# A change to a kernel

A Trainium2 kernel in raw Bass. Each change is traced through the code before it is run; then its result is given, and at the end why.

## The inputs

From the reference program:

~~~python
kernel_name = 'mk_gnn_resnorm_d1_gnn_r64_c692fb'
_drawn_inputs = setup_inputs
def setup_inputs(seed: int=0):
    np.random.seed(seed)
    _w = jnp.asarray
    def _rec_inputs():
        import jax
        import jax.numpy as jnp
        _gk = jax.random.key(seed)
        x = -0.000202 + 1 * jax.random.normal(jax.random.fold_in(_gk, 1), (50000, 64), jnp.float32)
        src = jax.random.randint(jax.random.fold_in(_gk, 2), (25000,), 0, 50000, jnp.int32)
        dst = jnp.minimum((50000 * jax.random.uniform(jax.random.fold_in(_gk, 3), (25000,)) ** 2.0).astype(jnp.int32), 49999)
        _o = jnp.argsort(dst, stable=True)
        src = src[_o]
        dst = dst[_o]
        edge_attr_64 = -6.74381e-05 + 0.999835 * jax.random.normal(jax.random.fold_in(_gk, 12), (25000, 64), jnp.float32)
        edge_type_10 = jax.random.randint(jax.random.fold_in(_gk, 13), (25000,), 0, 10, jnp.int32)
        return (x, src, dst, edge_attr_64, edge_type_10)
    x, src, dst, edge_attr_64, edge_type_10 = _rec_inputs()
    def _L0_gnn_setup():
        import jax, jax.numpy as jnp
        import numpy as np
        NEG_SLOPE = 0.01
        N_NODES = 100000
        N_EDGES = 1250000
        N_REL = 10
        D = 64
        key = jax.random.key(seed)
        ks = jax.random.split(key, 8)
        return {'nfeat': jax.random.normal(ks[0], (N_NODES, D), dtype=jnp.float32), 'efeat': jax.random.normal(ks[1], (N_EDGES, D), dtype=jnp.float32), 'relation_weight': jax.random.normal(ks[2], (N_REL, D, D), dtype=jnp.float32) * (1.0 / np.sqrt(D)), 'res_fc_w': jax.random.normal(ks[3], (D, D), dtype=jnp.float32) * (1.0 / np.sqrt(D)), 'res_fc2_w': jax.random.normal(ks[4], (D, D), dtype=jnp.float32) * (1.0 / np.sqrt(D)), 'src': jax.random.randint(ks[5], (N_EDGES,), 0, N_NODES, dtype=jnp.int32), 'dst': jnp.sort(jax.random.randint(ks[6], (N_EDGES,), 0, N_NODES, dtype=jnp.int32)), 'etype': jax.random.randint(ks[7], (N_EDGES,), 0, N_REL, dtype=jnp.int32)}
    _L0_gnn_all = _L0_gnn_setup()
    _L0_gnn_in = {k: v for k, v in _L0_gnn_all.items() if k in ('relation_weight', 'res_fc_w', 'res_fc2_w')}
    del _L0_gnn_all
    return {'x': x, 'src': src, 'dst': dst, 'edge_attr_64': edge_attr_64, 'edge_type_10': edge_type_10, 'L0_gnn_relation_weight': _L0_gnn_in['relation_weight'], 'L0_gnn_res_fc_w': _L0_gnn_in['res_fc_w'], 'L0_gnn_res_fc2_w': _L0_gnn_in['res_fc2_w']}
def setup_inputs(seed=0):
    import zlib
    import numpy as np
    out = dict(_drawn_inputs(seed))
    spreads = {}
    factors = {}
    for name, (base, spread) in spreads.items():
        noise = np.random.default_rng([zlib.crc32(name.encode()), seed]).standard_normal(out[name].shape)
        drawn = base * np.exp(spread * noise) if base else spread * noise
        out[name] = jnp.asarray(drawn.astype(out[name].dtype))
    for name, factor in factors.items():
        out[name] = (out[name] * factor).astype(out[name].dtype)
    return out
~~~

## The kernel

This version passes the check below. Parts that the changes do not touch are left out, as marked.

~~~python
from contextlib import ExitStack
import concourse.bass as bass
from concourse import mybir
ALU = mybir.AluOpType
ACT = mybir.ActivationFunctionType
AX = mybir.AxisListType
F32 = mybir.dt.float32
I32 = mybir.dt.int32
U8 = mybir.dt.uint8
P = 128
DMA = 16
COLS = 8
QUAD = 4
# ... lines 14 to 18 left out
RX = 13
RT = 2
RM = 4
RE = 3
RS = 4
RI = 4
# ... lines 25 to 28 left out
def wait(eng, sem, value):
    if value > 0:
        eng.wait_ge(sem, value)
def gnn_resnorm(nc, x, src, dst, eattr, etype, relw, resw, resw2, out):
    N, D = x.shape
    E = src.shape[0]
    R = relw.shape[0]
    T = -(-E // P)
    NS = -(-T // COLS)
# ... lines 38 to 45 left out
    def cols(s):
        return min(COLS, T - s * COLS)
    def groups(s):
        return cols(s) // QUAD
    G_BEFORE = [0]
    for s in range(NS):
        G_BEFORE.append(G_BEFORE[-1] + groups(s))
    Q_BEFORE = [2 * n for n in G_BEFORE]
    C_BEFORE = [QUAD * n for n in G_BEFORE]
    def tiles(s):
        return [d for d in range(3 * s + 3, 3 * s + 6) if 0 <= d < ND]
    LAST = NS + 3
    TR_DENSE, TR_PAIR, tr_uses = {}, {}, 0
    for s in range(-1, LAST + 1):
        for d in tiles(s)[0:1]:
            TR_DENSE[d], tr_uses = tr_uses, tr_uses + 1
        if 0 <= s - 2 < NS:
            for g in range(groups(s - 2)):
# ... lines 64 to 69 stand in the diff
    def columns(s):
        return [(j, side) for side in range(2) for j in range(cols(s)) if not (s in ROW_BLOCKS and (j, side) == (cols(s) - 1, 1))]
    E_NEED, e_count = [], [0] * RE
    for s in range(NS):
        e_count[s % RE] += (3 if s * COLS < LASTC else 2) * DMA
        E_NEED.append(e_count[s % RE])
    hist = nc.dram_tensor("hist", [P * T, D], F32).ap()
    typ_d = nc.dram_tensor("typ_d", [T, P], F32).ap()
    with ExitStack() as ctx:
        def sb(name, shape, dt=F32):
            return ctx.enter_context(nc.sbuf_tensor(name, shape, dt))
        def ps(name, shape):
            return ctx.enter_context(nc.psum_tensor(name, shape, F32))
        def sem(name):
            return ctx.enter_context(nc.semaphore(name))
        def sems(name, n):
            return [sem(f"{name}{i}") for i in range(n)]
        ident = sb("ident", [P, P])
        before = sb("before", [P, P])
        ones2 = sb("ones2", [P, 2])
        eps_t = sb("eps_t", [P, 1])
        w_rel = sb("w_rel", [P, R, D])
# ... lines 92 to 94 left out
        ends_i = sb("ends_i", [P, 2, T], I32)
        next_i = sb("next_i", [P, 2], I32)
        type_i = sb("type_i", [P, T], I32)
        type_f = sb("type_f", [P, T])
        type_T = sb("type_T", [P, 2, P])
        dst_f0 = sb("dst_f0", [P, T + 1])
        dst_f = sb("dst_f", [P, T + 1])
        same = sb("same", [P, T])
        start = sb("start", [P, T])
        row_i = sb("row_i", [P, T], I32)
        inf_f = sb("inf_f", [P, T + 1])
        sel = sb("sel", [P, T])
        scr = sb("scr", [P, T])
        m_all = sb("m_all", [P, T + 1])
        s_all = sb("s_all", [P, T + 1])
# ... lines 110 to 119 stand in the diff
        prod = sb("prod", [P, 512])
        wx = sb("wx", [P, COLS, D])
        delta = sb("delta", [P, 2, 2, COLS])
        wd = sb("wd", [P, 2, 2, COLS])
        rs = sb("rs", [P, 2, COLS])
        x_in = sb("x_in", [P, RI, 512])
        dT = sb("dT", [P, 2, 512])
        rd = sb("rd", [P, 2, 512])
        sqd = sb("sqd", [P, 2, 512])
        zd = sb("zd", [P, RZ, 512])
        zsd = sb("zsd", [P, DR])
        o_t = sb("o_t", [P, RO, 512])
        ssq = sb("ssq", [P, 2, 4, COLS])
# ... lines 133 to 148 left out
        xT_ps = ps("xT_ps", [P, COLS * P])
        t_ps = ps("t_ps", [P, 512])
        h_ps = ps("h_ps", [P, 512])
        tr_ps = ps("tr_ps", [P, 512])
        y_ps = ps("y_ps", [P, 1024])
        s_ps = ps("s_ps", [P, 512])
        YQ = 256
        consts, ident_done, before_done, pbase_done = sem("consts"), sem("ident_done"), sem("before_done"), sem("pbase_done")
        src_in, dst_in, far_set, type_in, next_in, w_in = sem("src_in"), sem("dst_in"), sem("far_set"), sem("type_in"), sem("next_in"), sem("w_in")
        next_set, resT, typeT_done, typeT_out, typ_saved = (
            sem("next_set"), sem("resT"), sem("typeT_done"), sem("typeT_out"), sem("typ_saved"))
        dst_cast, dst_masked, last_done, setup_w, setup_t, setup_d, setup_m = (
            sem("dst_cast"), sem("dst_masked"), sem("last_done"), sem("setup_w"), sem("setup_t"), sem("setup_d"), sem("setup_m"))
# ... lines 162 to 167 stand in the diff
        hist_stored = sems("hist_stored", RS)
        o_stored = sems("o_stored", RO)
        scattered = sems("scattered", RW)
        xT_done, masked, quad_done, eadd_done = sem("xT_done"), sem("masked"), sem("quad_done"), sem("eadd_done")
        tanh_done, prod_done, att_done, max_done = sem("tanh_done"), sem("prod_done"), sem("att_done"), sem("max_done")
        sub_done, delta_done, exp_done, wx_done = sem("sub_done"), sem("delta_done"), sem("exp_done"), sem("wx_done")
        chain_done, den_done, frec_done = sem("chain_done"), sem("den_done"), sem("frec_done")
        tr_in, tr_out, y_done, relu_done = sem("tr_in"), sem("tr_out"), sem("y_done"), sem("relu_done")
        zadd_done, zsum_done, zmid_done, dsq_done, dred_done = (
            sem("zadd_done"), sem("zsum_done"), sem("zmid_done"), sem("dsq_done"), sem("dred_done"))
        sqrt_done, rec_done, dmul_done = sem("sqrt_done"), sem("rec_done"), sem("dmul_done")
        h_done, uw_done, y12_done, pf_done = sem("h_done"), sem("uw_done"), sem("y12_done"), sem("pf_done")
        l_done, z1_done, z2_done, fsum_done, fsub_done = sem("l_done"), sem("z1_done"), sem("z2_done"), sem("fsum_done"), sem("fsub_done")
        fsq_done, red2_done, fmul_done, xfix_done = sem("fsq_done"), sem("red2_done"), sem("fmul_done"), sem("xfix_done")
        fx_pe, fx_v, fx_act, end_in, fix_out = sem("fx_pe"), sem("fx_v"), sem("fx_act"), sem("end_in"), sem("fix_out")
# ... lines 183 to 193 left out
        def pe_marks():
# ... lines 195 to 198 left out
            for s in range(-1, LAST + 1):
                main, e, f, d = 0 <= s < NS, s - 1, s - 2, tiles(s)
# ... lines 201 to 207 left out
                def quads(first, last):
                    if main:
                        for r in range(first, last):
                            mark(quad_done, s * R + r + 1, 16)
# ... lines 212 to 215 left out
                if main:
                    mark(eadd_done, s + 1, 2 * cols(s))
                if 0 <= e < NS:
                    mark(att_done, e + 1, 2 * cols(e))
# ... lines 220 to 239 left out
                if 0 <= s + 1 < NS:
                    mark(xT_done, s + 2, 2 * cols(s + 1))
# ... lines 242 to 245 left out
        def _(sp):
            def table(dram, tile, done):
                rows = dram[0:(P - 1) * T].rearrange("(p c) -> p c", c=T)
                sp.dma_start(tile[0:A0, 0:T], rows[0:A0, :]).then_inc(done, DMA)
                sp.dma_start(tile[A0:P - 1, 0:T], rows[A0:P - 1, :]).then_inc(done, DMA)
                sp.dma_start(tile[P - 1:P, 0:LASTC], dram[(P - 1) * T:E].rearrange("(a c) -> a c", a=1)).then_inc(done, DMA)
                sp.dma_start(tile[P - 1:P, LASTC:T], dram[0:T - LASTC].rearrange("(a c) -> a c", a=1)).then_inc(done, DMA)
            table(src, ends_i[:, 0, :], src_in)
            table(dst, ends_i[:, 1, :], dst_in)
            def load_x(d):
                if not 0 <= d < ND:
                    return
                if d >= RI:
                    sp.wait_ge(tr_in, TR_DENSE[d - RI] + 1)
                for a, b in x_parts(d):
                    sp.dma_start(x_in[a:b, d % RI, :], x[d * DB + a * DR:d * DB + b * DR, :].rearrange("(p j) f -> p (j f)", j=DR)
                                 ).then_inc(x_loaded[d % RI], DMA)
            def store_o(d):
                sp.wait_ge(dmul_done, d + 1)
                for a, b in x_parts(d):
                    sp.dma_start(out[d * DB + a * DR:d * DB + b * DR, :].rearrange("(p j) f -> p (j f)", j=DR), o_t[a:b, d % RO, :]
                                 ).then_inc(o_stored[d % RO], DMA)
            load_x(0)
            for n, w in enumerate([resw, resw, resw2]):
                sp.dma_start(res_rows[:, n * D:(n + 1) * D], w[:, :]).then_inc(w_in, DMA)
            table(etype, type_i[:, :], type_in)
            for h in range(2):
                sp.dma_start(w_rel[h * D:(h + 1) * D, :, :], relw.rearrange("r i o -> i r o")).then_inc(w_in, DMA)
            heads = dst[T:(P - 1) * T].rearrange("(p c) -> p c", c=T)
            sp.wait_ge(next_set, 1)
            sp.dma_start(next_i[0:P - 2, :], heads[:, 0:2]).then_inc(next_in, DMA)
            sp.dma_start(next_i[P - 2:P - 1, :], dst[(P - 1) * T:(P - 1) * T + 2].rearrange("(a c) -> a c", a=1)).then_inc(next_in, DMA)
# ... lines 278 to 284 stand in the diff
                             ).then_inc(typ_in[s % RT], DMA)
            edge_rows = eattr[0:(P - 1) * T, :].rearrange("(p c) f -> p c f", c=T)
            edge_last = eattr[(P - 1) * T:E, :].rearrange("(a c) f -> a c f", a=1)
            def load_e(s):
                if not 0 <= s < NS:
                    return
                wait(sp, eadd_done, s - RE + 1)
                c0, n = s * COLS, cols(s)
                n2 = min(n, LASTC - c0)
                done = e_in[s % RE]
                sp.dma_start(ea[0:A0, s % RE, 0:n, :], edge_rows[0:A0, c0:c0 + n, :]).then_inc(done, DMA)
                sp.dma_start(ea[A0:P - 1, s % RE, 0:n, :], edge_rows[A0:P - 1, c0:c0 + n, :]).then_inc(done, DMA)
                if n2 > 0:
                    sp.dma_start(ea[P - 1:P, s % RE, 0:n2, :], edge_last[:, c0:c0 + n2, :]).then_inc(done, DMA)
            def store_hist(e):
                sp.wait_ge(chain_done, C_BEFORE[e + 1])
                sp.dma_start(hist.rearrange("(p c) f -> p c f", c=T)[:, e * COLS:e * COLS + cols(e), :],
                             es[:, e % RS, 0:cols(e), :]).then_inc(hist_stored[e % RS], DMA)
            x_bytes = x.rearrange("n f -> (n f)").bitcast(U8)
            ROW = D * 4
# ... lines 305 to 313 stand in the diff
                    return
                s, j = ROW_BLOCKS[k], cols(ROW_BLOCKS[k]) - 1
                if part == 0:
                    sp.wait_ge(at_done, 1)
# ... lines 318 to 324 stand in the diff
                                 x_bytes[bass.DynSlice(at, ROW)].rearrange("(a c) -> a c", a=1)).then_inc(rows_in[k], DMA)
            load_x(1)
            load_x(2)
            load_e(0)
            sp.wait_ge(typeT_out, 2)
            sp.dma_start(typ_d[0:P, :], type_T[:, 0, :]).then_inc(typ_saved, DMA)
            sp.dma_start(typ_d[P:T, :], type_T[0:T - P, 1, :]).then_inc(typ_saved, DMA)
            sp.wait_ge(typ_saved, 2 * DMA)
            load_typ(0)
            load_x(3)
            load_e(1)
            for k in range(len(ROW_BLOCKS)):
                load_ids(k)
# ... lines 338 to 357 left out
        def _(pool):
# ... lines 359 to 366 left out
            (marks, ends), at = pe_marks(), [-1]
            def pace(n, scattered_blocks):
                step_end = ends[min(NS - 1, RW + 4 + scattered_blocks)]
                need = [k for k, (_, _, work) in enumerate(marks) if work <= min(n * PACE - LEAD if n < G_MOVES[NS] else n * PACE_OUT - LEAD_OUT, step_end)]
                if need and need[-1] > at[0]:
                    at[0] = need[-1]
                    pool.wait_ge(marks[at[0]][0], marks[at[0]][1])
            def gather(s):
                wait(pool, z2_done, s - RX + 1)
# ... lines 376 to 387 left out
            pool.affine_select(dst_f[:, :], dst_f[:, :], [[-1, T + 1]], ALU.is_ge, float(FAR),
# ... lines 389 to 395 left out
            def scatter(s):
                pool.wait_ge(fmul_done, s + 1)
                for j in range(cols(s)):
# ... lines 399 to 418 left out
            for k in range(RW):
                pool.wait_ge(scattered[k], sum(cols(s) for s in range(k, NS, RW)) * DMA)
            pool.wait_ge(fix_out, DMA)
        @block.tensor
        def _(pe):
            pe.wait_ge(ident_done, 1)
            pe.wait_ge(w_in, 5 * DMA)
            pe.transpose(s_ps[:, 0:D], res_rows[:, 0:2 * D], ident[0:D, 0:D])
            pe.transpose(s_ps[:, D:2 * D], res_rows[:, D:3 * D], ident[0:D, 0:D]).then_inc(resT, 1)
            pe.wait_ge(setup_t, 2 if T % COLS else 1)
            pe.transpose(y_ps[:, 0:P], type_f[:, 0:P], ident[:, :])
            pe.transpose(y_ps[0:T - P, P:2 * P], type_f[:, P:T], ident[:, :]).then_inc(typeT_done, 1)
            pe.wait_ge(dst_cast, 2)
            pe.matmul(y_ps[:, 512:512 + P], dst_f0[:, T - 1:T].to_broadcast([P, P]), ident[:, :],
                      start=True, stop=True).then_inc(last_done, 1)
            pe.wait_ge(setup_w, 7)
            def turn_in(s):
# ... lines 436 to 442 stand in the diff
                    mm = pe.transpose(xT_ps[:, k * P:(k + 1) * P], xsd[:, s % RX, j, :, :].rearrange("p a f -> p (a f)"),
                                      ident[:, :])
                mm.then_inc(xT_done, 1)
            def scores(e):
                pe.wait_ge(prod_done, e + 1)
                wait(pe, delta_done, e)
                if e >= 2:
                    pe.wait_ge(pf_done, Q_BEFORE[e - 1])
                half = cols(e) // 2
                b = (e % 2) * COLS
                for i in range(half):
                    mm = pe.matmul(s_ps[:, b + 2 * i:b + 2 * i + 2], prod[:, i * P:(i + 1) * P], ones2[:, :],
                                   start=True, stop=True)
                mm.then_inc(att_done, 1)
            def add_edges(s):
                pe.wait_ge(e_in[s % RE], E_NEED[s])
                wait(pe, tanh_done, s)
                half = cols(s) // 2
                for i in range(half):
# ... lines 462 to 478 stand in the diff
                wait(pe, tr_out, TR_DENSE[d])
                for j in range(4):
                    mm = pe.transpose(tr_ps[:, j * P:(j + 1) * P], x_in[:, d % RI, j * P:(j + 1) * P], ident[:, :])
                mm.then_inc(tr_in, 1)
            def dense_y(d):
                pe.wait_ge(tr_out, TR_DENSE[d] + 1)
                wait(pe, zadd_done, d)
                for j in range(4):
                    mm = pe.matmul(y_ps[:, j * 2 * P:(j + 1) * 2 * P], dT[:, d % 2, j * P:(j + 1) * P],
                                   bd_cat.rearrange("p k f -> p (k f)"), start=True, stop=True)
                mm.then_inc(y_done, 1)
            def pair_turn(f, g):
                pe.wait_ge(uw_done, f + 1)
                wait(pe, tr_out, TR_PAIR[f, g])
                for j in range(QUAD):
                    mm = pe.transpose(tr_ps[:, j * P:(j + 1) * P], uw[:, g * QUAD + j, :, :].rearrange("p k f -> p (k f)"),
                                      ident[:, :])
                mm.then_inc(tr_in, 1)
            def pair_y(f, q):
                pe.wait_ge(tr_out, TR_PAIR[f, q // 2] + 1)
                wait(pe, pf_done, Q_BEFORE[f] + q)
                wait(pe, delta_done, min(f + 2, NS))
                for j in range(2):
                    k = (q % 2) * 2 + j
                    mm = pe.matmul(s_ps[:, YQ + j * P:YQ + (j + 1) * P], uwT[:, q // 2, k * P:(k + 1) * P], bd_both[:, :],
                                   start=True, stop=True)
# ... lines 505 to 510 stand in the diff
                quarters = 2 * groups(f) if 0 <= f < NS else 0
                if D0 is not None:
                    dense_turn(D0)
                if main:
                    add_edges(s)
                if 0 <= e < NS:
                    scores(e)
                if D0 is not None:
                    dense_y(D0)
                if main:
                    quad(s, 0)
                if main:
                    quad(s, 1)
                if main:
                    quad(s, 2)
                if main:
                    quad(s, 3)
                if quarters > 0:
                    pair_turn(f, 0)
                if main:
                    quad(s, 4)
                if quarters > 2:
                    pair_turn(f, 1)
                if main:
                    quad(s, 5)
# ... lines 536 to 538 left out
                    dense_turn(D1)
                if main:
                    quad(s, 6)
                if quarters > 1:
                    pair_y(f, 1)
                if D1 is not None:
                    dense_y(D1)
                if main:
                    quad(s, 7)
                if quarters > 2:
                    pair_y(f, 2)
                if D2 is not None:
                    dense_turn(D2)
                if main:
# ... lines 553 to 559 stand in the diff
                    pair_y(f, 3)
                if s == NS + 1:
                    pe.wait_ge(fx_v, 8)
                    pe.transpose(xT_ps[:, 512:512 + P], msk[:, :], ident[:, :]).then_inc(fx_pe, 1)
                    pe.wait_ge(fx_v, 9)
                    pe.wait_ge(chain_done, T)
                    pe.wait_ge(den_done, NS)
                    pe.matmul(xT_ps[:, 0:D], off[:, :], es[:, (NS - 1) % RS, cols(NS - 1) - 1, :], start=True, stop=True)
                    pe.matmul(xT_ps[:, D:D + 1], off[:, :], s_all[:, T:T + 1], start=True, stop=True).then_inc(fx_pe, 1)
                if D2 is not None:
                    dense_y(D2)
                if s == NS + 2:
                    pe.wait_ge(fx_v, 15)
                    pe.transpose(xT_ps[:, 512:512 + P], before[:, :], ident[:, :]).then_inc(fx_pe, 1)
                    pe.wait_ge(fx_act, 3)
                    pe.matmul(xT_ps[:, 0:P], msk[:, :], bd_both[:, :], start=True, stop=True).then_inc(fx_pe, 1)
                if main:
                    quad(s, 9)
                if 0 <= s + 1 < NS:
                    turn_in(s + 1)
        @block.scalar
        def _(act):
            def tanh(e):
                n = cols(e) // 2 * P
# ... lines 584 to 589 stand in the diff
                act.copy(dT[:, d % 2, :], tr_ps[:, :]).then_inc(tr_out, 1)
            def dense_relu(d):
                act.wait_ge(y_done, d + 1)
                wait(act, zadd_done, d - 1)
                act.activation(rd[:, d % 2, :].rearrange("p (j f) -> p j f", j=4),
                               y_ps.rearrange("p (j k f) -> p j k f", j=4, k=2)[:, :, 0, :], ACT.Relu,
                               scale=1.0 - SLOPE).then_inc(relu_done, 1)
            def dense_square(d):
                act.wait_ge(zmid_done, d + 1)
                wait(act, dred_done, d - 1)
                act.activation(sqd[:, d % 2, :], zd[:, d % RZ, :], ACT.Square).then_inc(dsq_done, 1)
            def dense_norm(d):
                s = d // 3
                act.wait_ge(rec_done, s + 1)
                wait(act, o_stored[d % RO], d // RO * DMA)
# ... lines 605 to 608 left out
            def weights(e):
                act.wait_ge(delta_done, e + 1)
                wait(act, den_done, e - 1)
                act.activation(wd[:, e % 2, :, 0:cols(e)], delta[:, e % 2, :, 0:cols(e)], ACT.Exp).then_inc(exp_done, 1)
            def weigh(e, g):
                act.wait_ge(exp_done, e + 1)
                wait(act, chain_done, C_BEFORE[e])
# ... lines 616 to 618 left out
            def heads(f, g):
                act.wait_ge(frec_done, f + 1)
                wait(act, uw_done, f)
# ... lines 622 to 624 left out
            def pair_copy(f, g):
# ... lines 626 to 628 left out
                act.copy(uwT[:, g, :], tr_ps[:, :]).then_inc(tr_out, 1)
            def pair_out(f, q):
                act.wait_ge(y12_done, Q_BEFORE[f] + q + 1)
                wait(act, z1_done, f)
                act.copy(l12[:, 2 * q:2 * q + 2, :, :],
                         s_ps[:, YQ:YQ + 2 * P].rearrange("p (j k f) -> p j k f", j=2, k=2)).then_inc(pf_done, 1)
            def roots(s):
                wait(act, dred_done, min(ND, 3 * s + 3))
                wait(act, red2_done, min(NS, s - 3))
                wait(act, rec_done, s - 1)
                act.activation(sd[:, s % 2, :, :], ssq[:, s % 2, :, :], ACT.Sqrt, scale=1.0 / D, bias=eps_t[:, 0:1]).then_inc(sqrt_done, 1)
                act.activation(fix[:, 15:16], eps_t[:, 0:1], ACT.Exp)
            def final_square(f):
                act.wait_ge(fsub_done, f + 1)
                wait(act, red2_done, f)
                act.activation(sqf[:, 0:cols(f), :], zcf[:, f % 2, 0:cols(f), :], ACT.Square).then_inc(fsq_done, 1)
            def final_out(f, s):
                act.wait_ge(rec_done, s + 1)
                if f >= RW:
                    act.wait_ge(scattered[f % RW], sum(cols(n) for n in range(f % RW, f, RW)) * DMA)
                for j in range(cols(f)):
                    ins = act.activation(out_r[:, f % RW, j, :], zcf[:, f % 2, j, :], ACT.Copy, scale=rstd[:, s % 2, 3, j:j + 1])
                ins.then_inc(fmul_done, 1)
            act.wait_ge(setup_m, 2)
            for s in range(-1, LAST + 1):
                e, f, l, o = s - 1, s - 2, s - 3, s - 4
                D0, D1, D2 = (n if n in tiles(s) else None for n in (3 * s + 3, 3 * s + 4, 3 * s + 5))
                DP = 3 * s + 2 if 3 * s + 2 in tiles(s - 1) else None
                quarters, done = 2 * groups(f) if 0 <= f < NS else 0, tiles(s - 1)
                if 0 <= e < NS:
                    tanh(e)
                if s == 0:
                    act.wait_ge(xT_done, 1)
                    act.copy(xfix[:, :], xsd[:, 0, 0, 1, :]).then_inc(xfix_done, 1)
                if D0 is not None:
                    dense_copy(D0)
                if 0 <= f < NS:
                    for g in range(groups(f)):
                        heads(f, g)
                for n in tiles(s - 2)[2:3]:
# ... lines 669 to 674 stand in the diff
                if DP is not None:
                    dense_square(DP)
                if 0 <= o - 1 < NS and s <= NS:
                    final_out(o - 1, s - 1)
                if quarters > 0:
                    pair_copy(f, 0)
                if 0 <= e < NS and groups(e) > 1:
                    weigh(e, 1)
                if quarters > 2:
                    pair_copy(f, 1)
                if s >= 0:
                    roots(s)
                if quarters > 0:
# ... lines 688 to 714 left out
                if s == NS + 2:
                    act.wait_ge(fx_pe, 4)
                    act.copy(msk[:, :], xT_ps[:, 512:512 + P]).then_inc(fx_act, 1)
                    act.wait_ge(fx_pe, 5)
                    act.copy(off[:, :], xT_ps[:, 0:P]).then_inc(fx_act, 1)
# ... lines 720 to 729 left out
        def _(v):
# ... lines 731 to 743 left out
            v.memset(inf_f[:, T:T + 1], 0.0)
            v.wait_ge(setup_m, 1)
            v.memset(ones2[0:D, 0:1], 1.0)
            v.memset(ones2[D:P, 1:2], 1.0).then_inc(setup_m, 1)
            v.wait_ge(type_in, 4 * DMA)
            for c0, s_n, half in [(0, T // COLS, COLS // 2), (T // COLS * COLS, 1, T % COLS // 2)]:
                if half:
                    c1 = c0 + s_n * 2 * half
                    v.tensor_copy(type_f[:, c0:c1].rearrange("p (s h i) -> p s i h", h=2, i=half),
                                  type_i[:, c0:c1].rearrange("p (s i h) -> p s i h", h=2, i=half)).then_inc(setup_t, 1)
            v.wait_ge(resT, 1)
            v.wait_ge(setup_w, 2)
            for h in range(2):
# ... lines 757 to 762 stand in the diff
            v.tensor_copy(type_T[:, 0, :], y_ps[:, 0:P]).then_inc(typeT_out, 1)
            v.tensor_copy(type_T[0:T - P, 1, :], y_ps[0:T - P, P:2 * P]).then_inc(typeT_out, 1)
            v.wait_ge(dst_in, 4 * DMA)
            v.wait_ge(next_in, 2 * DMA)
            v.tensor_copy(dst_f0[:, 0:T], ends_i[:, 1, :]).then_inc(dst_cast, 1)
            v.tensor_copy(dst_f0[:, T:T + 1], next_i[:, 0:1]).then_inc(dst_cast, 1)
            def masks_of_ends():
                v.wait_ge(last_done, 1)
                v.wait_ge(before_done, 1)
                v.wait_ge(dst_cast, 2)
                v.scalar_tensor_tensor(msk[:, :], y_ps[:, 512:512 + P], dst_f0[:, 0:1], before[:, :], ALU.is_equal, ALU.mult).then_inc(setup_m, 1)
                v.wait_ge(setup_m, 3)
                v.tensor_scalar(off[:, :], msk[:, :], -1.0, NONE, ALU.add, ALU.mult).then_inc(setup_m, 1)
            def tables():
# ... lines 777 to 782 left out
                v.tensor_scalar(start[:, 1:T], same[:, 0:T - 1], -1.0, BIG, ALU.add, ALU.mult).then_inc(setup_d, 1)
            def rows():
                v.wait_ge(setup_d, 2)
                v.tensor_tensor(scr[:, :], same[:, :], inf_f[:, 0:T], ALU.add).then_inc(setup_d, 1)
                v.tensor_tensor(sel[:, :], inf_f[:, 0:T], same[:, :], ALU.mult).then_inc(setup_d, 1)
                v.wait_ge(setup_d, 5)
                v.scalar_tensor_tensor(row_i[:, :], scr[:, :], float(FAR), dst_f[:, 0:T], ALU.mult, ALU.add)
                v.tensor_reduce(fix[:, 0:1], sel[:, :], AX.X, ALU.add)
                v.tensor_reduce(fix[:, 1:2], inf_f[:, 0:T], AX.X, ALU.add).then_inc(setup_d, 1)
                v.wait_ge(setup_d, 6)
                v.tensor_tensor(fix[:, 2:3], fix[:, 0:1], fix[:, 1:2], ALU.subtract).then_inc(setup_d, 1)
                v.tensor_tensor(sel[:, :], inf_f[:, 0:T], inf_f[:, 1:T + 1], ALU.subtract)
                v.wait_ge(pbase_done, 1)
                v.tensor_tensor(fix_i[:, 0:1], fix[:, 1:2], pbase[:, :], ALU.add)
                v.wait_ge(setup_d, 7)
                v.tensor_scalar(fix[:, 3:4], fix[:, 2:3], 1.0, float(FAR), ALU.add, ALU.mult).then_inc(setup_d, 1)
                v.wait_ge(setup_d, 8)
                v.tensor_tensor(fix_i[:, 1:2], fix[:, 3:4], dst_f[:, 0:1], ALU.add).then_inc(setup_d, 1)
            def mask(s, r):
                n = cols(s) * P
# ... lines 803 to 810 stand in the diff
                v.wait_ge(tanh_done, e + 1)
                wait(v, att_done, e)
                v.tensor_tensor(prod[:, 0:n], t_ps[:, 0:n], g_t[:, 0:n], ALU.mult).then_inc(prod_done, 1)
            def score_max(e):
                c, n = e * COLS, cols(e)
                b = (e % 2) * COLS
                v.wait_ge(att_done, e + 1)
                if e == 0:
                    v.wait_ge(setup_d, 3)
                wait(v, max_done, e)
                v.tensor_tensor_scan(m_all[:, c + 1:c + 1 + n], start[:, c:c + n], s_ps[:, b:b + n],
                                     m_all[:, c:c + 1], ALU.add, ALU.max).then_inc(max_done, 1)
            def differences(e):
                c, n = e * COLS, cols(e)
                b = (e % 2) * COLS
                v.wait_ge(max_done, e + 1)
                wait(v, exp_done, e - 1)
                v.tensor_tensor(delta[:, e % 2, 1, 0:n], m_all[:, c:c + n], m_all[:, c + 1:c + 1 + n], ALU.subtract).then_inc(sub_done, 1)
                v.tensor_tensor(delta[:, e % 2, 0, 0:n], s_ps[:, b:b + n], m_all[:, c + 1:c + 1 + n], ALU.subtract)
            def restarts(e):
                c, n = e * COLS, cols(e)
                v.wait_ge(sub_done, e + 1)
                v.tensor_tensor(delta[:, e % 2, 1, 0:n], delta[:, e % 2, 1, 0:n], start[:, c:c + n], ALU.add).then_inc(delta_done, 1)
            def sum_one(e, j):
                if j >= cols(e):
# ... lines 836 to 838 left out
                wait(v, chain_done, c)
# ... lines 840 to 843 left out
                v.scalar_tensor_tensor(es[:, e % RS, j, :], old, wd[:, e % 2, 1, j:j + 1], wx[:, j, :],
                                       ALU.mult, ALU.add).then_inc(chain_done, 1)
            def sums(e):
                c, n = e * COLS, cols(e)
                v.wait_ge(exp_done, e + 1)
                wait(v, den_done, e)
                v.tensor_tensor_scan(s_all[:, c + 1:c + 1 + n], wd[:, e % 2, 1, 0:n], wd[:, e % 2, 0, 0:n],
                                     s_all[:, c:c + 1], ALU.mult, ALU.add).then_inc(den_done, 1)
            def inverse(e):
                c, n = e * COLS, cols(e)
# ... lines 854 to 857 left out
            def dense_add(d):
                v.wait_ge(relu_done, d + 1)
                wait(v, dmul_done, d - RZ + 1)
# ... lines 861 to 865 left out
            def dense_centre(d):
                v.wait_ge(zsum_done, d + 1)
                z = zd[:, d % RZ, :].rearrange("p (j f) -> p j f", f=D)
                v.scalar_tensor_tensor(z, zsd[:, :].unsqueeze(2).to_broadcast([P, DR, D]), -1.0 / D, z, ALU.mult, ALU.add).then_inc(zmid_done, 1)
            def dense_sum(d):
                v.wait_ge(dsq_done, d + 1)
                wait(v, sqrt_done, d // 3 - 1)
                v.tensor_reduce(ssq[:, d // 3 % 2, d % 3, :], sqd[:, d % 2, :].rearrange("p (j f) -> p j f", f=D), AX.X,
                                ALU.add).then_inc(dred_done, 1)
            def inverse_roots(s):
                v.wait_ge(sqrt_done, s + 1)
                wait(v, fmul_done, s - 5)
                wait(v, dmul_done, min(ND, 3 * (s - 1)))
                v.reciprocal(rstd[:, s % 2, :, :], sd[:, s % 2, :, :]).then_inc(rec_done, 1)
            def pair(f):
                n = cols(f)
# ... lines 882 to 886 left out
                v.tensor_tensor(uw[:, 0:n, 1, :], h_t[:, 0:n, :], xd, ALU.mult).then_inc(uw_done, 1)
            def leaky(f):
                n = cols(f)
                v.wait_ge(pf_done, Q_BEFORE[f + 1])
                l = l12[:, 0:n, :, :].rearrange("p j k f -> p (j k f)")
                v.scalar_tensor_tensor(l, l, SLOPE, l, ALU.mult, ALU.max).then_inc(l_done, 1)
            def final_add(f):
                n = cols(f)
                v.wait_ge(l_done, f + 1)
                v.tensor_tensor(zf[:, 0:n, :], l12[:, 0:n, 0, :], l12[:, 0:n, 1, :], ALU.add).then_inc(z1_done, 1)
            def final_add_x(f):
                n = cols(f)
                v.wait_ge(z1_done, f + 1)
                v.tensor_tensor(zf[:, 0:n, :], zf[:, 0:n, :], xsd[:, f % RX, 0:n, 1, :], ALU.add).then_inc(z2_done, 1)
            def final_sum(f):
                n = cols(f)
                v.wait_ge(z2_done, f + 1)
                v.tensor_reduce(zs[:, 0:n], zf[:, 0:n, :], AX.X, ALU.add).then_inc(fsum_done, 1)
            def final_centre(f):
                n = cols(f)
                v.wait_ge(fsum_done, f + 1)
                wait(v, fmul_done, f - 1)
                v.scalar_tensor_tensor(zcf[:, f % 2, 0:n, :], zs[:, 0:n].unsqueeze(2).to_broadcast([P, n, D]), -1.0 / D,
                                       zf[:, 0:n, :], ALU.mult, ALU.add).then_inc(fsub_done, 1)
            def final_squares(f):
                n = cols(f)
                v.wait_ge(fsq_done, f + 1)
                wait(v, sqrt_done, f + 3)
                v.tensor_reduce(ssq[:, f % 2, 3, 0:n], sqf[:, 0:n, :], AX.X, ALU.add).then_inc(red2_done, 1)
            masks_of_ends()
            for s in range(-1, LAST + 1):
                main, e, f, l = 0 <= s < NS, s - 1, s - 2, s - 3
# ... lines 919 to 925 left out
                if main:
                    mask(s, 0)
                if main:
                    mask(s, 1)
                if on:
                    score_max(e)
                if main:
                    mask(s, 2)
                if on:
                    differences(e)
                if main:
                    mask(s, 3)
                if on:
                    restarts(e)
                if ending:
                    pair(f)
                if DP is not None:
# ... lines 943 to 950 stand in the diff
                    dense_add(D0)
                if on:
# ... lines 953 to 959 stand in the diff
                if D0 is not None:
                    dense_total(D0)
# ... lines 962 to 975 stand in the diff
                    final_centre(l)
                if on:
# ... lines 978 to 984 stand in the diff
                    dense_total(D1)
                if D1 is not None:
                    dense_centre(D1)
                if late:
                    final_squares(l)
                if on:
# ... lines 991 to 997 stand in the diff
                    inverse(e)
                if ending:
                    leaky(f)
                    final_add(f)
                if main:
                    product(s)
                if ending:
                    final_add_x(f)
                if D0 is not None:
                    dense_sum(D0)
                if s == NS:
                    v.wait_ge(max_done, NS)
                    v.tensor_tensor(scr[:, :], sel[:, :], m_all[:, 1:T + 1], ALU.mult).then_inc(fx_v, 1)
# ... lines 1011 to 1013 left out
                    v.tensor_tensor(before[:, :], xT_ps[:, 0:P], msk[:, :], ALU.mult).then_inc(fx_v, 1)
# ... lines 1015 to 1021 left out
                    v.tensor_scalar(fix[:, 5:6], fix[:, 4:5], -1.0, None, ALU.mult).then_inc(fx_v, 1)
                if D1 is not None:
                    dense_sum(D1)
                if s == NS + 1:
                    v.wait_ge(fx_act, 2)
                    v.tensor_tensor(msk[:, :], before[:, :], msk[:, :], ALU.mult).then_inc(fx_v, 1)
                    v.wait_ge(fx_pe, 2)
                    v.tensor_copy(off[:, :], xT_ps[:, 512:512 + P]).then_inc(fx_v, 1)
                    v.tensor_tensor(scr[:, :], sel[:, :], s_all[:, 1:T + 1], ALU.mult).then_inc(fx_v, 1)
# ... lines 1031 to 1034 left out
                    v.scalar_tensor_tensor(fix[:, 8:9], fix[:, 7:8], fix[:, 6:7], xT_ps[:, D:D + 1], ALU.mult, ALU.add).then_inc(fx_v, 1)
# ... lines 1036 to 1038 left out
                    v.scalar_tensor_tensor(before[:, 0:D], es_end[:, :], fix[:, 6:7], xT_ps[:, 0:D], ALU.mult, ALU.add).then_inc(fx_v, 1)
                    v.wait_ge(fx_v, 13)
                    v.tensor_scalar(es_end[:, :], before[:, 0:D], fix[:, 9:10], None, ALU.mult).then_inc(fx_v, 1)
# ... lines 1042 to 1044 left out
                    v.tensor_tensor(before[:, D:2 * D], es_end[:, :], xfix[:, :], ALU.mult).then_inc(fx_v, 1)
                if s == NS + 2:
                    v.wait_ge(fx_act, 4)
                    v.scalar_tensor_tensor(off[:, :], off[:, :], SLOPE, off[:, :], ALU.mult, ALU.max).then_inc(fx_v, 1)
# ... lines 1049 to 1055 left out
                    v.scalar_tensor_tensor(before[:, D:2 * D], fix[:, 13:14].to_broadcast([P, D]), -1.0 / D, es_end[:, :],
                                           ALU.mult, ALU.add).then_inc(fx_v, 1)
                    v.wait_ge(fx_v, 20)
                    v.scalar_tensor_tensor(off[:, 0:D], before[:, D:2 * D], 1.0, before[:, D:2 * D], ALU.mult, ALU.mult,
# ... lines 1060 to 1065 left out
def kernel(**inputs):
# ... lines 1067 to 1071 left out
    for name in ["x", "src", "dst", "edge_attr_64", "edge_type_10", "L0_gnn_relation_weight", "L0_gnn_res_fc_w",
# ... lines 1073 to 1079 left out
~~~

## The check

Each version is built for the chip and then run in the instruction-level simulator with its race detector on. The run must end, and the outputs must be finite and agree with the reference within bounds. A version can fail by a data race, a semaphore race, a deadlock, NaN or inf, wrong values, a read of memory that it has not written, or a refusal by the build. The simulator fills memory that was never written with NaN and refuses most reads of bytes that still belong to an earlier tile.

## Change 1, to the kernel above

~~~diff
--- before.py
+++ after.py
@@ -64,6 +64,10 @@
                 TR_PAIR[s - 2, g], tr_uses = tr_uses, tr_uses + 1
         for d in tiles(s)[1:3]:
             TR_DENSE[d], tr_uses = tr_uses, tr_uses + 1
+    RB = R - 1
+    PLAIN_AT = 4
+    def quad_count(m):
+        return m // RB * R + m % RB + (2 if m % RB >= PLAIN_AT else 1)
     ROW_BLOCKS = list(range(5, 25, 3)) + [24]
     CHUNK = 8
     PER_STEP = 6
@@ -110,10 +114,11 @@
         pbase = sb("pbase", [P, 1])
         fix = sb("fix", [P, 16])
         fix_i = sb("fix_i", [P, 2], I32)
-        row_ids = sb("row_ids", [1, len(ROW_BLOCKS), P], I32)
+        row_ids = sb("row_ids", [len(ROW_BLOCKS), P], I32)
         xsd = sb("xsd", [P, RX, COLS, 2, D])
         typ = sb("typ", [P, RT, COLS * P])
         xm = sb("xm", [P, RM, COLS * P])
+        xc = sb("xc", [P, COLS * P])
         ea = sb("ea", [P, RE, COLS, D])
         es = sb("es", [P, RS, COLS, D])
         g_t = sb("g_t", [P, 512])
@@ -162,6 +167,7 @@
         gathered = sems("gathered", RX)
         rows_in, ids_in = sems("rows_in", len(ROW_BLOCKS)), sem("ids_in")
         at_done = sem("at_done")
+        plain_done, dif_done = sem("plain_done"), sem("dif_done")
         typ_in = sems("typ_in", RT)
         e_in = sems("e_in", RE)
         x_loaded = sems("x_loaded", RI)
@@ -278,7 +284,7 @@
             def load_typ(s):
                 if not 0 <= s < NS:
                     return
-                wait(sp, masked, (s - RT + 1) * R)
+                wait(sp, masked, (s - RT + 1) * RB)
                 n = cols(s) * P
                 sp.dma_start(typ[:, s % RT, 0:n],
                              typ_d.rearrange("c e -> (c e)")[s * COLS * P:s * COLS * P + n].partition_broadcast(P)
@@ -305,9 +311,9 @@
             def load_ids(k):
                 c = ROW_BLOCKS[k] * COLS + cols(ROW_BLOCKS[k]) - 1
                 every = dst[0:(P - 1) * T].rearrange("(p c) -> c p", c=T)
-                sp.dma_start(row_ids[0:1, k, 0:P - 1], every[c:c + 1, :], allow_slow_non_contiguous=True).then_inc(ids_in, DMA)
+                sp.dma_start(row_ids[k:k + 1, 0:P - 1], every[c:c + 1, :], allow_slow_non_contiguous=True).then_inc(ids_in, DMA)
                 last = (P - 1) * T + c if c < LASTC else c - LASTC
-                sp.dma_start(row_ids[0:1, k, P - 1:P], dst[last:last + 1].rearrange("(a c) -> a c", a=1)).then_inc(ids_in, DMA)
+                sp.dma_start(row_ids[k:k + 1, P - 1:P], dst[last:last + 1].rearrange("(a c) -> a c", a=1)).then_inc(ids_in, DMA)
             def rows_at(n):
                 k, part = divmod(n, P // CHUNK)
                 if not 0 <= n < len(ROW_BLOCKS) * (P // CHUNK):
@@ -318,7 +324,7 @@
                     wait(sp, z2_done, s - RX + 1)
                 p0 = part * CHUNK
                 ids = [sp.alloc_register(f"id{n}_{i}") for i in range(CHUNK)]
-                sp.load(ids, row_ids[0:1, k, p0:p0 + CHUNK])
+                sp.load(ids, row_ids[k:k + 1, p0:p0 + CHUNK])
                 for i in range(CHUNK):
                     at = sp.snap(ids[i], donate=True, min_val=0, max_val=(N - 1) * ROW)
                     sp.dma_start(xsd[p0 + i:p0 + i + 1, s % RX, j, 1, :].bitcast(U8),
@@ -436,7 +442,8 @@
                 pe.wait_ge(gathered[s % RX], sum(len(columns(n)) for n in range(s % RX, s + 1, RX)) * DMA)
                 if s in ROW_BLOCKS:
                     pe.wait_ge(rows_in[ROW_BLOCKS.index(s)], P * DMA)
-                wait(pe, masked, s * R)
+                wait(pe, masked, s * RB)
+                wait(pe, plain_done, s)
                 half = cols(s) // 2
                 for j in range(cols(s)):
                     k = j % 2 * half + j // 2
@@ -462,17 +469,23 @@
                     mm = pe.matmul(h_ps[:, i * P:(i + 1) * P], ea[:, s % RE, 2 * i:2 * i + 2, :].rearrange("p h f -> p (h f)"),
                                    ident[:, :], start=(i == 0), stop=False, skip_group_check=True)
                 mm.then_inc(eadd_done, 1)
-            def quad(s, r):
-                pe.wait_ge(masked, s * R + r + 1)
-                if r == 0:
+            def quad(s, at):
+                plain = at == PLAIN_AT
+                r = RB if plain else at - (at > PLAIN_AT)
+                if plain:
+                    pe.wait_ge(plain_done, s + 1)
+                else:
+                    pe.wait_ge(masked, s * RB + r + 1)
+                if at == 0:
                     wait(pe, prod_done, s)
-                b = (s * R + r) % RM
                 n = cols(s) // 2 * P
+                moving = xc[:, :] if plain else xm[:, (s * RB + r) % RM, :]
+                w = w_rel[:, r, :]
                 for h in range(2):
-                    pe.matmul(t_ps[h * D:(h + 1) * D, 0:n], w_rel[0:D, r, :], xm[0:D, b, h * n:(h + 1) * n],
-                              start=(r == 0), stop=(r == R - 1), skip_group_check=True)
-                    mm = pe.matmul(h_ps[(1 - h) * D:(2 - h) * D, 0:n], w_rel[D:P, r, :], xm[D:P, b, (1 - h) * n:(2 - h) * n],
-                                   start=False, stop=(r == R - 1), skip_group_check=True)
+                    pe.matmul(t_ps[h * D:(h + 1) * D, 0:n], w[0:D, :], moving[0:D, h * n:(h + 1) * n],
+                              start=(at == 0), stop=(at == R - 1), skip_group_check=True)
+                    mm = pe.matmul(h_ps[(1 - h) * D:(2 - h) * D, 0:n], w[D:P, :], moving[D:P, (1 - h) * n:(2 - h) * n],
+                                   start=False, stop=(at == R - 1), skip_group_check=True)
                 mm.then_inc(quad_done, 1)
             def dense_turn(d):
                 pe.wait_ge(x_loaded[d % RI], x_need(d))
@@ -505,6 +518,7 @@
                 mm.then_inc(y12_done, 1)
             pe.wait_ge(typeT_out, 2)
             pe.wait_ge(setup_m, 3)
+            pe.wait_ge(dif_done, 1)
             for s in range(-1, LAST + 1):
                 main, e, f = 0 <= s < NS, s - 1, s - 2
                 D0, D1, D2 = (n if n in tiles(s) else None for n in (3 * s + 3, 3 * s + 4, 3 * s + 5))
@@ -553,7 +567,8 @@
                     quad(s, 8)
                 if s == NS:
                     pe.wait_ge(max_done, NS)
-                    pe.wait_ge(masked, NS * R)
+                    pe.wait_ge(masked, NS * RB)
+                    pe.wait_ge(plain_done, NS)
                     pe.matmul(xT_ps[:, 0:P], m_all[:, T:T + 1].to_broadcast([P, P]), ident[:, :],
                               start=True, stop=True).then_inc(fx_pe, 1)
                 if quarters > 3:
@@ -584,6 +599,11 @@
                 act.wait_ge(quad_done, (e + 1) * R)
                 wait(act, prod_done, e)
                 act.activation(g_t[:, 0:n], h_ps[:, 0:n], ACT.Tanh).then_inc(tanh_done, 1)
+            def plain(s):
+                n = cols(s) * P
+                act.wait_ge(xT_done, s + 1)
+                wait(act, quad_done, (s - 1) * R + PLAIN_AT + 1 if s > 0 else 0)
+                act.copy(xc[:, 0:n], xT_ps[:, 0:n]).then_inc(plain_done, 1)
             def dense_copy(d):
                 act.wait_ge(tr_in, TR_DENSE[d] + 1)
                 wait(act, zadd_done, d - 1)
@@ -669,6 +689,8 @@
                     dense_norm(n)
                 if D0 is not None:
                     dense_relu(D0)
+                if 0 <= s < NS:
+                    plain(s)
                 if 0 <= e < NS:
                     weights(e)
                     weigh(e, 0)
@@ -757,6 +779,8 @@
                 q = slice(h * D, (h + 1) * D)
                 v.tensor_copy(bd_cat[q, 0, q], s_ps[q, 0:D]).then_inc(setup_w, 1)
                 v.tensor_copy(bd_both[q, q], s_ps[q, D:2 * D]).then_inc(setup_w, 1)
+            v.wait_ge(w_in, 5 * DMA)
+            v.tensor_tensor(w_rel[:, 0:RB, :], w_rel[:, 0:RB, :], w_rel[:, RB:R, :].to_broadcast([P, RB, D]), ALU.subtract).then_inc(dif_done, 1)
             v.wait_ge(setup_w, 6)
             v.scalar_tensor_tensor(bd_cat[:, 1, :], bd_cat[:, 0, :], SLOPE, ident[:, :], ALU.mult, ALU.add).then_inc(setup_w, 1)
             v.wait_ge(typeT_done, 1)
@@ -803,8 +827,9 @@
                 if r == 0:
                     v.wait_ge(xT_done, s + 1)
                     v.wait_ge(typ_in[s % RT], turn(s, RT) * DMA)
-                wait(v, quad_done, s * R + r + 1 - RM)
-                v.scalar_tensor_tensor(xm[:, (s * R + r) % RM, 0:n], typ[:, s % RT, 0:n], float(r), xT_ps[:, 0:n],
+                m = s * RB + r
+                wait(v, quad_done, quad_count(m - RM) if m >= RM else 0)
+                v.scalar_tensor_tensor(xm[:, m % RM, 0:n], typ[:, s % RT, 0:n], float(r), xT_ps[:, 0:n],
                                        ALU.is_equal, ALU.mult).then_inc(masked, 1)
             def product(e):
                 n = cols(e) // 2 * P
@@ -943,8 +968,6 @@
                     dense_centre(DP)
                 if main:
                     mask(s, 4)
-                if main:
-                    mask(s, 5)
                 if DP is not None:
                     dense_sum(DP)
                 if D0 is not None:
@@ -953,7 +976,7 @@
                     sum_one(e, 0)
                     sum_one(e, 1)
                 if main:
-                    mask(s, 6)
+                    mask(s, 5)
                 if on:
                     sum_one(e, 2)
                     sum_one(e, 3)
@@ -962,14 +985,14 @@
                 if late:
                     final_sum(l)
                 if main:
-                    mask(s, 7)
+                    mask(s, 6)
                 if on:
                     sum_one(e, 4)
                     sum_one(e, 5)
                 if s >= 0:
                     inverse_roots(s)
                 if main:
-                    mask(s, 8)
+                    mask(s, 7)
                 if D0 is not None:
                     dense_centre(D0)
                 if late:
@@ -978,7 +1001,7 @@
                     sum_one(e, 6)
                     sum_one(e, 7)
                 if main:
-                    mask(s, 9)
+                    mask(s, 8)
                 if D1 is not None:
                     dense_add(D1)
                 if D1 is not None:
@@ -991,7 +1014,7 @@
                     sums(e)
                 if s == 0:
                     v.wait_ge(ids_in, 2 * len(ROW_BLOCKS) * DMA)
-                    v.tensor_scalar(row_ids[:, :, :], row_ids[:, :, :], float(4 * D), None, ALU.mult).then_inc(at_done, 1)
+                    v.tensor_scalar(row_ids[:, :], row_ids[:, :], float(4 * D), None, ALU.mult).then_inc(at_done, 1)
                 if s == 2:
                     rows()
                 if on:
~~~

### Trace

1. Hunks in order.
- Constants: `RB = R - 1` = 9, `PLAIN_AT = 4`, and `quad_count(m)`.
- Tiles: `row_ids` goes from [1, 8, 128] to [8, 128]; `xc` [128, 1024] fp32 is added.
- Semaphores: `plain_done`, `dif_done`.
- `load_typ`: waits on `masked` in units of `RB`.
- `load_ids`, `rows_at`: row k of `row_ids` is now partition k.
- `turn_in`: waits `masked` s*RB and `plain_done` s before writing `xT_ps`.
- `quad(s, at)`: new order; `at == 4` uses `xc` and relation 9.
- PE start: `pe.wait_ge(dif_done, 1)`. PE at `s == NS`: `masked`, `plain_done`.
- ACT: new `plain(s)`, reading `xT_ps` and writing `xc`.
- DVE: `w_rel` differences; `mask` index m; one mask fewer per step, later masks renumbered; 2-D `row_ids` scaling.

2. Sizes: E = 25000, T = 196, NS = 25, R = 10. Steps 0 to 23 have 8 columns, step 24 has 4. `ROW_BLOCKS` is 5, 8, 11, 14, 17, 20, 23, 24, so eight rows.

3. Algebra. Does dropping mask 9 lose an edge type? For type r < 9 the sum is (W_r − W_9)x + W_9 x; for type 9 only W_9 x remains. DVE subtracts row 9 from `w_rel[:, 0:RB, :]` and leaves row 9 alone. The in-place output and its first input match element for element; the broadcast row lies outside the output. Both inputs start at partition 0. Rounding is ordinary fp32. Closed.

4. Who writes `w_rel` first? Three residual DMAs and two `w_rel` DMAs increment `w_in`, 5*16 = 80. DVE runs `v.wait_ge(w_in, 5 * DMA)`, then `.then_inc(dif_done, 1)`. PE waits on it before any quad. The DVE instruction precedes its `typeT_done` wait and needs nothing from PE beyond the setup already queued, so no cycle forms.

5. `quad` numbering. Positions 0..3 use r = 0..3, position 4 uses r = 9, and positions 5..9 use r = 4..8. Each still increments `quad_done` once, so tanh's `(e + 1) * R` remains 10 per step. `start=(at == 0)` and `stop=(at == R - 1)` are the first and last issued. The h-half slices of `xc` span 2n columns: 1024 normally, 512 at step 24, exactly what `plain` writes.

6. Does mask slot reuse still wait for the right quad? At s=0, mask 4 (m=4) reuses slot 0 and waits quad_count(0)=1. Mask 7 waits quad_count(3)=4. Mask 8 waits quad_count(4)=6, positions 0..5, the last being r=4. At s=1, mask 0 is m=9, slot 1; m−4=5 gives 7, position 6, which is r=5. At s=24, mask 8 is m=224; m−4=220 is 24*9+4, so 246. All are exact. `masked` ends at 225 and PE waits NS*RB = 225.

7. Could `plain` and mask 8 deadlock? Mask 8 of step s needs position 5, hence position 4, hence `plain(s)`. On ACT, `plain(s)` follows tanh(s−1), `dense_copy(D0)`, `heads(f, g)`, a dense norm and `dense_relu(D0)`. Those need quads of s−1, PE's `dense_turn` and `dense_y` issued before quad 0, `inverse` of the step before, and roots of step s−1. None needs a mask of step s beyond those already free. DVE's `dense_sum(DP)` after mask 4 waits on ACT's square, which follows `plain` and `weigh`; `weigh` needs `restarts(e)`, issued before mask 4. No cycle in the printed lines.

8. `xc` reuse: `plain(s)` waits quad_done (s−1)*10+5, exactly after the plain quad of s−1. At s=0 the wait is zero and no earlier reader exists. `quad` waits `plain_done` s+1. Closed for SBUF.

9. `xT_ps` overwrite: `turn_in(s)` waits `wait(pe, masked, s * RB)` and `wait(pe, plain_done, s)`, so both readers of step s−1 are done. The fix-up matmul at NS waits 225 and 25. No byte is written while it is being read.

10. `load_typ(s)`, s=2: waits 9, the masks of block 0, whose slot it takes. At s=24 it waits 23*9 = 207, the masks of blocks 0..22. Correct.

11. `row_ids`: each partition k receives 127 + 1 elements by two DMAs; DVE waits `2 * len(ROW_BLOCKS) * DMA` = 256, scales eight partitions from partition 0, and SP waits `at_done` 1 before loading. Values reach 49999*256 = 12,799,744, below 2^24. The register load now starts at partition k in 0..7; the Trainium skill does not say whether a register load restricts that. Space: `xc` adds 4096 B per partition and `row_ids` gives back 4096 − 512 = 3584 B, a growth of 512 B; the total cannot be formed because declarations are left out.

12. Neighbours of the added ACT read. `plain(s)` does `act.wait_ge(xT_done, s + 1)` and reads `xT_ps[:, 0:n]`. DVE's `mask(s, 0)` does `v.wait_ge(xT_done, s + 1)` and reads `xT_ps[:, 0:n]`, as do masks 1..8. `xT_ps` is 1024 fp32, two banks; both engines read both banks on all four quadrants in most steps. Does anything order ACT's copy against the masks? `plain` waits only `xT_done` and `quad_done` of the previous block. No mask waits on `plain_done`, except mask 8 indirectly through position 5. Masks 0..3 need only quads up to s*10, which the PE stream completes without `plain`; masks 4..7 need quads up to s*10+4. So eight of the nine masks are free to run beside the copy.

13. Does a read beside a read matter? The data is the same, so no byte race exists. However, the Trainium skill's page "PSUM — Partial Sum Buffer" states that two engines on one bank and quadrant at once raise PSUM_COLLISION, explicitly including a ScalarE read with a VectorE read, and that colliding reads mostly return wrong data. Semaphores must therefore separate them by bank.

14. How does the rest of the code treat this bank rule? `scores(e)` alternates columns 0-7 and 8-15 of `s_ps` through `b = (e % 2) * COLS`, yet still waits `delta_done` e; `pair_y` writes columns from 256 and waits `delta_done` f+2. The columns are disjoint, so these waits keep engines off one bank. `dense_add` waits `relu_done` before DVE follows ACT on `y_ps`. The new ACT read has no such partner wait. Before the change only DVE read `xT_ps` in the main loop.

15. Can timing separate them anyway? At s=0 `plain` follows only a small copy and the dense tile work, while nine masks of up to 1024 columns fill the DVE step. Nothing forces a gap, and 25 steps repeat the exposure.

16. Weighing. Algebra, counts, `xc` reuse, `w_rel` ordering and queue cycles close. Lesser doubts are the partition-k register load and 512 B of growth. The standing fault is the unordered ACT and DVE access to both banks of `xT_ps`, a bank conflict by the skill's rule. Its weight depends on the detector treating read against read as a conflict, which leaves real room for a pass. The forecast is a PSUM bank conflict between `plain(s)` and the masks of the same step.

Verdict before the run: it fails with a data race (chance of passing: 44 in 100).

### Result

The version failed with a data race.

~~~text
PsumBankConflict: PSUM bank conflict (core 0): Activation READ(xT_ps) and the earlier DVE READ(xT_ps) both use PSUM bank 0, partitions 0-31, and nothing orders them: the earlier instruction is DVE instruction #44 and engine Activation is only synchronized with DVE instructions through #39.
Prior Instruction I-9499 : DVE TensorScalarPtr out=[dt.float32@xm_set+3072:[[4096, 128], [1, 1024]]] in=[dt.float32@typ_set:[[2048, 128], [1, 1024]], 3, dt.float32@xT_ps_set:[[1024, 128], [1, 1024]]] op0=AluOpType.is_equal reverse0=False op1=AluOpType.mult reverse1=False apply_transpose=False is_tensor_scalar_addr=False is_scalar_tensor_tensor=True is_tensor_tensor_scan=False negate_second_output=False  update:S[masked]++1
Current Instruction I-6840 : ACT TensorCopy wait:S[xT_done]>=1 out=[dt.float32@xc_set:[[1024, 128], [1, 1024]]] in=[dt.float32@xT_ps_set:[[1024, 128], [1, 1024]]]  update:S[plain_done]++1
~~~

## Why change 1 failed

Another version passed the same check. Against the failing version:

~~~diff
--- before.py
+++ after.py
@@ -443,7 +443,6 @@
                 if s in ROW_BLOCKS:
                     pe.wait_ge(rows_in[ROW_BLOCKS.index(s)], P * DMA)
                 wait(pe, masked, s * RB)
-                wait(pe, plain_done, s)
                 half = cols(s) // 2
                 for j in range(cols(s)):
                     k = j % 2 * half + j // 2
@@ -568,7 +567,6 @@
                 if s == NS:
                     pe.wait_ge(max_done, NS)
                     pe.wait_ge(masked, NS * RB)
-                    pe.wait_ge(plain_done, NS)
                     pe.matmul(xT_ps[:, 0:P], m_all[:, T:T + 1].to_broadcast([P, P]), ident[:, :],
                               start=True, stop=True).then_inc(fx_pe, 1)
                 if quarters > 3:
@@ -680,6 +678,8 @@
                 if s == 0:
                     act.wait_ge(xT_done, 1)
                     act.copy(xfix[:, :], xsd[:, 0, 0, 1, :]).then_inc(xfix_done, 1)
+                if 0 <= s < NS:
+                    plain(s)
                 if D0 is not None:
                     dense_copy(D0)
                 if 0 <= f < NS:
@@ -689,8 +689,6 @@
                     dense_norm(n)
                 if D0 is not None:
                     dense_relu(D0)
-                if 0 <= s < NS:
-                    plain(s)
                 if 0 <= e < NS:
                     weights(e)
                     weigh(e, 0)
@@ -825,7 +823,7 @@
             def mask(s, r):
                 n = cols(s) * P
                 if r == 0:
-                    v.wait_ge(xT_done, s + 1)
+                    v.wait_ge(plain_done, s + 1)
                     v.wait_ge(typ_in[s % RT], turn(s, RT) * DMA)
                 m = s * RB + r
                 wait(v, quad_done, quad_count(m - RM) if m >= RM else 0)
~~~

The new ACT copy in `plain(s)` and the DVE masks of the same block read `xT_ps` with nothing between them. `plain` has `act.wait_ge(xT_done, s + 1)`; `mask(s, 0)` has `v.wait_ge(xT_done, s + 1)`. Both start from PE's transposes, and neither waits for the other.

The message names one pair. I-9499 compares with 3 and writes at `xm_set+3072`, which is slot 3, so it is mask 3 of block 0. I-6840 waits `xT_done` >= 1, so it is `plain(0)`. They meet in bank 0, partitions 0-31. Mask 3 needs no quad at s=0, so it can run before or beside the copy.

The kernel before the change lacked this copy; its printed masks were ordered against PE by `xT_done` and `masked`.

The cure is `v.wait_ge(plain_done, s + 1)` in mask 0: every mask of the block then follows the copy. The `plain_done` waits in `turn_in` and at `s == NS` become redundant, because `masked` now implies `plain_done`. Moving `plain(s)` ahead of the dense work is likely to keep DVE from waiting longer; the wait without the move is not run.

The rule is on the PSUM skill page and in the message: ScalarE and VectorE reads of one bank and quadrant must not coincide. By that page, where they overlap on a chip the run completes with error 1004 and the colliding reads mostly return wrong data.

The trace in hindsight. The forecast was right. Steps 12 and 13 decided it: both engines start from `xT_done` with no wait between them, and a read against a read counts.

Step 12, "eight of the nine masks are free", is too many: where DP is set, `dense_sum(DP)` stands before mask 5 and waits `dsq_done`, which ACT's `dense_square(DP)` raises after `plain(s)`. Masks 0 to 4 are then free, five; step 7 had noted that order.

Step 14, "only DVE read `xT_ps` in the main loop", holds only for the `main` steps: later in the same loop ACT copies it at `s == NS + 2`. Its `dense_add` reading rests partly on left-out lines.

The message settles step 16's doubt over read against read. The later pass settles, for the build and the simulator only, the register load at partition k.

To carry over. When a change gives a second engine a read of a PSUM bank and quadrant that another engine already reads, look for what orders the two readers against each other, directly or through another engine's waits, not only for what orders each reader after the writer.
